# A change to a kernel

A Trainium2 kernel in raw Bass. Each change is traced through the code before it is run; then its result is given, and at the end why.

## The inputs

From the reference program:

~~~python
kernel_name = 'mk_gnn_resnorm_d1_gnn_r8_6ab0a4'
_drawn_inputs = setup_inputs
def setup_inputs(seed: int=0):
    np.random.seed(seed)
    _w = jnp.asarray
    def _rec_inputs():
        import jax
        import jax.numpy as jnp
        _gk = jax.random.key(seed)
        x = -0.0005121 + 1.001 * jax.random.normal(jax.random.fold_in(_gk, 1), (6250, 64), jnp.float32)
        src = jax.random.randint(jax.random.fold_in(_gk, 2), (200000,), 0, 6250, jnp.int32)
        dst = jax.random.randint(jax.random.fold_in(_gk, 3), (200000,), 0, 6250, jnp.int32)
        _o = jnp.argsort(dst, stable=True)
        src = src[_o]
        dst = dst[_o]
        return (x, src, dst)
    x, src, dst = _rec_inputs()
    def _L0_gnn_setup():
        import jax, jax.numpy as jnp
        import numpy as np
        N_NODES = 6250
        N_EDGES = 100000
        IN_CH = 64
        HID = 128
        OUT_CH = 64
        BN_EPS = 1e-05
        key = jax.random.key(seed)
        k = jax.random.split(key, 6)
        x = jax.random.normal(k[0], (N_NODES, IN_CH), dtype=jnp.float32)
        edge_index = jax.random.randint(k[1], (2, N_EDGES), 0, N_NODES, dtype=jnp.int64)
        gamma = jnp.ones((IN_CH,), dtype=jnp.float32)
        beta = jnp.zeros((IN_CH,), dtype=jnp.float32)
        W1 = jax.random.normal(k[2], (2 * IN_CH, HID), dtype=jnp.float32) * 0.05
        b1 = jnp.zeros((HID,), dtype=jnp.float32)
        W2 = jax.random.normal(k[3], (HID, OUT_CH), dtype=jnp.float32) * 0.05
        b2 = jnp.zeros((OUT_CH,), dtype=jnp.float32)
        return {'x': x, 'edge_index': edge_index, 'gamma': gamma, 'beta': beta, 'W1': W1, 'b1': b1, 'W2': W2, 'b2': b2}
    _L0_gnn_all = _L0_gnn_setup()
    _L0_gnn_in = {k: v for k, v in _L0_gnn_all.items() if k in ('gamma', 'beta', 'W1', 'b1', 'W2', 'b2')}
    del _L0_gnn_all
    return {'x': x, 'src': src, 'dst': dst, 'L0_gnn_gamma': _L0_gnn_in['gamma'], 'L0_gnn_beta': _L0_gnn_in['beta'], 'L0_gnn_W1': _L0_gnn_in['W1'], 'L0_gnn_b1': _L0_gnn_in['b1'], 'L0_gnn_W2': _L0_gnn_in['W2'], 'L0_gnn_b2': _L0_gnn_in['b2']}
def setup_inputs(seed=0):
    import zlib
    import numpy as np
    out = dict(_drawn_inputs(seed))
    spreads = {'L0_gnn_gamma': (1.0, 0.2),
     'L0_gnn_beta': (0.0, 0.504),
     'L0_gnn_b1': (0.0, 0.1),
     'L0_gnn_b2': (0.0, 0.1)}
    factors = {}
    for name, (base, spread) in spreads.items():
        noise = np.random.default_rng([zlib.crc32(name.encode()), seed]).standard_normal(out[name].shape)
        drawn = base * np.exp(spread * noise) if base else spread * noise
        out[name] = jnp.asarray(drawn.astype(out[name].dtype))
    for name, factor in factors.items():
        out[name] = (out[name] * factor).astype(out[name].dtype)
    return out
~~~

## The kernel

This version passes the check below. Parts that the changes do not touch are left out, as marked.

~~~python
import concourse.bass as bass
import concourse.mybir as mybir
import numpy as np
from contextlib import ExitStack
def edge_conv_program(nc, x, src, dst, gamma, beta, W1, b1, W2, b2, out):
    f32, i32, bf16 = mybir.dt.float32, mybir.dt.int32, mybir.dt.bfloat16
    ALU, ACT, AX = mybir.AluOpType, mybir.ActivationFunctionType, mybir.AxisListType
    P = 128
    N, C = x.shape
    E = src.shape[0]
    HID = W1.shape[1]
    C1 = C + 1
    TG = 4
    GE = TG * P
    WI = 2
    WE = WI * GE
    SL = 42
    NPC = 3
    SR = SL * NPC
    WB = 7
    NI = -(-E // (2 * WE)) * WI
    NW = -(-(NI // WI) // WB) * WB
    NI = NW * WI
    S = NW * WE
    BASE = (0, E - S)
    TILES = S // P
    SB = 112
    NB = TILES // SB
    PN, TN = 125, N // 125
# ... lines 30 to 36 stand in the diff
    GROUPS = [(w, w + WB) for w in range(0, LB, WB)] + [(LB, NW - 2), (NW - 2, NW)]
    ROWS = 64 + SL
    SCALE = -(2.0 ** 112)
    EPS = 1e-5
    FAR = 1.0e6
# ... lines 42 to 57 stand in the diff
            taken_at += [(k, place)] * fill[k][place]
        tiles += want
    gathered = [k for k in range(NI) if k not in picked]
# ... lines 61 to 67 stand in the diff
    xp_dram = nc.dram_tensor("xp_dram", [N + SL, C], f32, kind="Internal").ap()
    ctx = ExitStack()
    with ctx:
        def sb(name, shape, dt=f32):
            return ctx.enter_context(nc.sbuf_tensor(name, shape, dt))
        def pb(name, shape, dt=f32):
            return ctx.enter_context(nc.psum_tensor(name, shape, dt))
        def sem(name):
            return ctx.enter_context(nc.semaphore(name))
        ident = sb("ident", [P, P])
# ... lines 78 to 82 left out
        slot_row = sb("slot_row", [P, SL])
# ... lines 84 to 86 left out
        zeros_f = sb("zeros_f", [P, C])
        src_t = sb("src_t", [P, 2 * NB * P], i32)
        src_ix = sb("src_ix", [P, NB, SB, 2], i32)
        dst_r = sb("dst_r", [NW, 2, WE + 2], i32)
        win_key = sb("win_key", [NW, 2])
# ... lines 92 to 98 stand in the diff
        first_a = sb("first_a", [1, 2, NW + 1], i32)
        first_o = sb("first_o", [1, 2, NW + 1], i32)
        first_f = sb("first_f", [1, 2, NW + 1])
        span = sb("span", [1, 2, NW])
        order = sb("order", [1, 8])
        in_order = sb("in_order", [1, 1], i32)
        tail_ix = sb("tail_ix", [P, WB], i32)
        tail_f = sb("tail_f", [P, WB])
        tail_far = sb("tail_far", [P, WB])
        xtab = sb("xtab", [P, NPC, TN, C], bf16)
        late = sb("late", [P, TN * C])
# ... lines 110 to 125 left out
        xs = sb("xs", [P, NX, TG, 2, C])
# ... lines 127 to 130 left out
        runmax = sb("runmax", [P, 2, GE])
        rows = sb("rows", [P, 2, TG * 2, C1])
        xwin = sb("xwin", [ROWS, WB, C])
        bias2 = sb("bias2", [ROWS, WB, C])
        y = sb("y", [ROWS, WB, C])
        norm = sb("norm", [ROWS, 5, WB])
# ... lines 137 to 148 left out
        src_b = src_t[0:PN, 0:2 * GE]
        xn = late[:, 0:TN * C].rearrange("p (t c) -> p t c", c=C)
        xg = late[:, 0:2 * GE].rearrange("p (u e) -> p u e", u=2)
        onehot = late[0:SR, 2 * GE:4 * GE].bitcast(bf16).rearrange("p (u h e) -> p u h e", u=2, h=2)
        pick = late[:, 4 * GE:4 * GE + 2 * TG * 2 * SL].rearrange("p (u n s) -> p u n s", u=2, s=SL)
# ... lines 154 to 159 stand in the diff
        src_f = rb[:, :, :].rearrange("p s e -> p (s e)").bitcast(f32)[0:SB, 0:2 * NB * P]\
            .rearrange("p (h b e) -> p h b e", h=2, b=NB)
        last_r = hid[0:NW, :, :, :].rearrange("p a h e -> p a (h e)")
        ps_x = pb("ps_x", [P, GE])
        ps_h = pb("ps_h", [HID, 2, GE])
# ... lines 165 to 175 stand in the diff
        node_keys_ps = ps_k[0:PN, :].bitcast(bf16)
        ps_sum = ps_g[:, 0:C]
        ps_var = ps_g[:, 0:2]
        ps_bias = ps_g[:, 0:1]
        ps_slot = ps_m[0:SR, 0:1]
# ... lines 181 to 190 stand in the diff
        pads_ready = sem("pads_ready")
        src_f_ready, src_ps, src_ix_ready = sem("src_f_ready"), sem("src_ps"), sem("src_ix_ready")
        xt_ps, xt_sb = sem("xt_ps"), sem("xt_sb")
        part_ready, sum_ps, xc_ready, sq_ready, var_ps = sem("part_ready"), sem("sum_ps"), sem("xc_ready"), sem("sq_ready"), sem("var_ps")
        std_in, std_ready, fold_ready, bias_ps, weights_ready = sem("std_in"), sem("std_ready"), sem("fold_ready"), sem("bias_ps"), sem("weights_ready")
        keys_ready, reset_ready, step_ready = sem("keys_ready"), sem("reset_ready"), sem("step_ready")
        last_r_ready, last_ps, last_ready = sem("last_r_ready"), sem("last_ps"), sem("last_ready")
        order_ready, order_ps, flag_ready = sem("order_ready"), sem("order_ps"), sem("flag_ready")
        slot_ps, slot_key_ready = sem("slot_ps"), sem("slot_key_ready")
        firsts_ready, tail_ps, tail_ready = sem("firsts_ready"), sem("tail_ps"), sem("tail_ready")
        a_ps, a_hi, a_rest, a_mid, a_lo = sem("a_ps"), sem("a_hi"), sem("a_rest"), sem("a_mid"), sem("a_lo")
        a_out = [sem(f"a_out{s}") for s in range(NS)]
        keys_out, xp_out = sem("keys_out"), sem("xp_out")
        dve_step = sem("dve_step")
        rows_in = [sem(f"rows_in{u}") for u in range(NX)]
        key_in = [sem(f"key_in{s}") for s in range(NS)]
        rst_in = [sem(f"rst_in{s}") for s in range(NS)]
        aw_in = [sem(f"aw_in{s}") for s in range(NS)]
        xwin_in = sem("xwin_in")
        src_b_in, node_key_ready, node_ps = sem("src_b_in"), sem("node_key_ready"), sem("node_ps")
        oh_ready, segment_ps = sem("oh_ready"), sem("segment_ps")
        distance, onehot_ready, pick_ready = sem("distance"), sem("onehot_ready"), sem("pick_ready")
        x_ps, x_sb = sem("x_ps"), sem("x_sb")
        hid_ps, hid_sb = sem("hid_ps"), sem("hid_sb")
        turn_ps, run_ready = sem("turn_ps"), sem("run_ready")
        rows_sb = sem("rows_sb")
        acc_ps, acc_free = sem("acc_ps"), sem("acc_free")
        end_step, end_sq, end_std, xwin_used = sem("end_step"), sem("end_sq"), sem("end_std"), sem("xwin_used")
        y_ready, y_out, tail_out = sem("y_ready"), sem("y_out"), sem("tail_out")
        g_in, g_pair_in, g_x_ps, g_x_sb = sem("g_in"), sem("g_pair_in"), sem("g_x_ps"), sem("g_x_sb")
        g_hid_ps, g_hid_sb, g_msg_ps, g_msg = sem("g_hid_ps"), sem("g_hid_sb"), sem("g_msg_ps"), sem("g_msg")
        g_col, g_merged, g_block, g_acc_ps, g_acc_sb = sem("g_col"), sem("g_merged"), sem("g_block"), sem("g_acc_ps"), sem("g_acc_sb")
        g_step, g_sq, g_std, g_x_in, g_y, g_out = sem("g_step"), sem("g_sq"), sem("g_std"), sem("g_x_in"), sem("g_y"), sem("g_out")
# ... lines 224 to 237 left out
        def _(sp):
            for h in range(2):
                tiles = src[BASE[h]:BASE[h] + S].rearrange("(b q e) -> q b e", q=SB, e=P)
                sp.dma_start(src_tv[0:SB, h, 0, :], tiles[:, 0, :]).then_inc(src_first, 16)
# ... lines 242 to 245 left out
            sp.dma_start(dst_r[0:1, 0, 1:WE + 2], overlapped(dst, 0, 1, WE + 1, WE)).then_inc(dst_in, 16)
            sp.dma_start(dst_r[1:97, 0, :], overlapped(dst, WE - 1, 96, WE + 2, WE)).then_inc(dst_in, 16)
            sp.dma_start(dst_r[97:NW, 0, :], overlapped(dst, 97 * WE - 1, NW - 97, WE + 2, WE)).then_inc(dst_in, 16)
            sp.dma_start(dst_r[0:96, 1, :], overlapped(dst, E - S - 1, 96, WE + 2, WE)).then_inc(dst_in, 16)
            sp.dma_start(dst_r[96:NW - 1, 1, :], overlapped(dst, E - S + 96 * WE - 1, NW - 97, WE + 2, WE)).then_inc(dst_in, 16)
            sp.dma_start(dst_r[NW - 1:NW, 1, 0:WE + 1], overlapped(dst, E - WE - 1, 1, WE + 1, WE)).then_inc(dst_in, 16)
            for h in range(2):
                tiles = src[BASE[h]:BASE[h] + S].rearrange("(b q e) -> q b e", q=SB, e=P)
                sp.dma_start(src_tv[0:SB, h, 1:NB, :], tiles[:, 1:NB, :]).then_inc(src_in, 16)
            def load_src(m):
                if m > 0:
                    sp.wait_ge(node_key_ready, m)
                for h in range(2):
                    e0 = BASE[h] + picked[m] * GE
                    sp.dma_start(src_b[:, h * GE:(h + 1) * GE],
                                 src[e0:e0 + GE].rearrange("(a e) -> a e", a=1).to_broadcast([PN, GE])).then_inc(src_b_in, 16)
# ... lines 262 to 267 left out
            sp.wait_ge(zeros_ready, 2)
            sp.dma_start(a_dram[N:N + SL, :, :].rearrange("n w c -> n (w c)"), zeros[0:SL, :]).then_inc(keys_out, 16)
            sp.dma_start(xp_dram[N:N + SL, :], zeros_f[0:SL, :]).then_inc(xp_out, 16)
# ... lines 271 to 282 left out
            def load_window(w):
                s = w % NS
                sp.dma_start(kb[0:SR, s, :], keys_dram[w:w + 1, :].to_broadcast([SR, 2 * WE])).then_inc(key_in[s], 16)
# ... lines 286 to 291 left out
            def load_nodes(b):
                if b > 0:
                    sp.wait_ge(xwin_used, b)
                for p in range(WB):
                    for h in range(2):
                        first = sp.value_load(first_o[0:1, h, b * WB + p:b * WB + p + 1], min_val=0, max_val=N)
                        sp.dma_start(xwin[h * 64:h * 64 + SL, p, :], xp_dram[bass.ds(first, SL), :]).then_inc(xwin_in, 16)
            def store_nodes(b):
                sp.wait_ge(y_ready, b + 1)
                for w in range(b * WB, (b + 1) * WB):
                    if w > 0:
                        sp.wait_ge(y_out, 32 * w)
                    for h in range(2):
                        first = sp.value_load(first_o[0:1, h, w:w + 1], min_val=0, max_val=N - SL)
                        sp.dma_start(out[bass.ds(first, SL), :], y[h * 64:h * 64 + SL, w % WB, :]).then_inc(y_out, 16)
            with sp.If(windowed == 1):
# ... lines 308 to 318 left out
                for w in range(NW):
                    sp.wait_ge(run_ready, (w + 1) * WI)
# ... lines 321 to 329 left out
                sp.wait_ge(tail_out, 16 * WB)
# ... lines 331 to 343 left out
        def _(pool):
            pool.memset(ident[:, :], 0.0).then_inc(consts_ready, 1)
# ... lines 346 to 348 left out
            pool.iota(slot_row[:, :], pattern=[[1, SL]], base=1, channel_multiplier=0,
                      allow_small_or_imprecise_dtypes=True).then_inc(consts_ready, 1)
            pool.iota(slot_rep[:, :], pattern=[[1, SL], [0, NPC]], base=1, channel_multiplier=0,
                      allow_small_or_imprecise_dtypes=True).then_inc(consts_ready, 1)
            pool.iota(part_col[:, :], pattern=[[0, 1]], base=0, channel_multiplier=1,
                      allow_small_or_imprecise_dtypes=True).then_inc(consts_ready, 1)
            def gather(g):
                k = gathered[g]
                u = g % NX
                if g >= NX:
# ... lines 359 to 365 stand in the diff
            pool.wait_ge(src_ix_ready, 2)
            for g in range(NX):
                gather(g)
            pool.wait_ge(flag_ready, 1)
            windowed = pool.value_load(in_order[0:1, 0:1], min_val=0, max_val=1)
            with pool.If(windowed == 1):
                pool.wait_ge(src_ix_ready, 5)
                for g in range(NX, len(gathered)):
                    gather(g)
                def scatter(p):
                    pool.indirect_dma_start(out[:, :], bass.IndirectOffsetOnAxis(ap=tail_ix[0:ROWS, p:p + 1], axis=0),
                                            y[:, p, :], None, bounds_check=N - 1, oob_is_err=False).then_inc(tail_out, 16)
                pool.wait_ge(tail_ready, 1)
                pool.wait_ge(y_ready, LB // WB + 1)
                pool.wait_ge(y_out, 32 * LB)
                for p in range(WB - 2):
                    scatter(p)
                pool.wait_ge(y_ready, LB // WB + 2)
                for p in range(WB - 2, WB):
# ... lines 385 to 391 stand in the diff
                    pool.wait_ge(g_in, loaded)
                    for side in range(2):
                        pool.indirect_dma_start(pair[:, side, :], None, x[:, :],
                                                bass.IndirectOffsetOnAxis(ap=pair_ix[:, side:side + 1], axis=0)).then_inc(g_pair_in, 16)
                edge_tiles(pool, edge_tile)
        @block.scalar
        def _(act):
            act.wait_ge(pads_ready, 3)
            act.dma_start(first_a[:, 0, :], bass.AP(tensor=dst.tensor, offset=0, ap=[[0, 1], [WE, NW + 1], [1, 1]]),
                          allow_slow_non_contiguous=True).then_inc(win_in, 16)
            act.dma_start(first_a[:, 1, 0:NW], bass.AP(tensor=dst.tensor, offset=E - S, ap=[[0, 1], [WE, NW], [1, 1]]),
# ... lines 403 to 410 left out
            act.dma_start(b2b[:, :], b2.rearrange("(a c) -> a c", a=1).to_broadcast([P, C])).then_inc(par_in, 16)
# ... lines 412 to 414 left out
            for g in range(XG):
                t0, t1 = g * TG, min(TN, g * TG + TG)
                act.wait_ge(xt_ps, g + 1)
                act.activation(xt[:, t0 * PN:t1 * PN], ps_xt[g % 2][0:C, 0:(t1 - t0) * PN], ACT.Copy).then_inc(xt_sb, 1)
# ... lines 419 to 422 left out
            def split_hi(g):
# ... lines 424 to 427 left out
                act.activation(a_st[0:PN, g % NS, 0:t1 - t0, 0, :],
                               ps_a[g % 3][0:PN, 0:(t1 - t0) * HID].rearrange("p (t c) -> p t c", c=HID), ACT.Copy).then_inc(a_hi, 1)
            def split_mid(g):
                t0, t1 = g * TG, min(TN, g * TG + TG)
                act.wait_ge(a_rest, g + 1)
                act.activation(a_st[0:PN, g % NS, 0:t1 - t0, 1, :],
                               ps_a[g % 3][0:PN, 0:(t1 - t0) * HID].rearrange("p (t c) -> p t c", c=HID), ACT.Copy).then_inc(a_mid, 1)
            def x_piece(g, w):
                t0, t1 = g * TG, min(TN, g * TG + TG)
                if w == 0:
                    act.activation(xtab[0:PN, 0, t0:t1, :], xn[0:PN, t0:t1, :], ACT.Copy).then_inc(x_hi, 1)
                else:
                    act.wait_ge(x_rest, g + 1)
                    act.activation(xtab[0:PN, 1, t0:t1, :], xn[0:PN, t0:t1, :], ACT.Copy).then_inc(x_mid, 1)
# ... lines 442 to 450 left out
            act.activation(down[:, :, :], step[:, :, :], ACT.Relu, scale=-1.0, accum_out=order_col[:, :]).then_inc(order_ready, 1)
            last_v = last_key[:, :, :, :].rearrange("p (w i) t h -> p t w i h", i=WI)
            for n, (i, h) in enumerate(LAST_GROUPS):
                act.wait_ge(last_ps, n + 1)
                act.activation(last_v[:, :, :, i, h], ps_src[n % 2][:, 0:TG * NW].rearrange("p (t w) -> p t w", w=NW),
                               ACT.Copy).then_inc(last_ready, 1)
# ... lines 457 to 461 left out
            act.wait_ge(cols_ready, 1)
# ... lines 463 to 465 left out
            act.wait_ge(cols_ready, 2)
# ... lines 467 to 469 left out
            with act.If(windowed == 1):
                def window_onehot(k):
# ... lines 472 to 475 left out
                    if k >= 2:
                        act.wait_ge(hid_ps, k - 1)
# ... lines 478 to 483 left out
                def norm_square(n, c0, c1):
                    act.wait_ge(end_step, n * ND + 6)
                    if n > 0:
                        act.wait_ge(y_out, 32 * WB * min(n, LB // WB))
                    act.activation(y[:, c0:c1, :], bias2[:, c0:c1, :], ACT.Square).then_inc(end_sq, 1)
                def norm_std(n, c0, c1):
# ... lines 490 to 510 stand in the diff
                            act.wait_ge(turn_ps, k - 1)
                        for h in range(2):
                            act.activation(hid[:, k % 2, h, :], ps_h[:, h, :], ACT.Relu, bias=bias1[:, :]).then_inc(hid_sb, 1)
                    if k in ends:
                        norm_square(*ends[k])
                    if k - 1 in ends:
                        norm_std(*ends[k - 1])
                    if k + 1 < NI:
                        window_onehot(k + 1)
                    if segment < PICKED and k == first_step[segment - 1] + 3:
# ... lines 521 to 524 left out
            with act.Else():
                def edge_tile(i, first):
# ... lines 527 to 531 left out
                    act.activation(xg[0:C, 0, 0:2 * P], ps_x[0:C, 0:2 * P], ACT.Copy).then_inc(g_x_sb, 1)
# ... lines 533 to 535 left out
                def node_block(b, first):
                    act.wait_ge(g_acc_ps, b + 1)
                    act.wait_ge(g_step, b * 6 + 1)
                    act.activation(acc[:, :], ps_acc[:, 0:C1], ACT.Copy).then_inc(g_acc_sb, 1)
# ... lines 540 to 545 left out
        def _(dve):
            done = [0]
            def chain(ins):
                done[0] += 1
                ins.then_inc(dve_step, 1)
                dve.wait_ge(dve_step, done[0])
            dve.memset(dst_r[0:1, 0, 0:1], -1).then_inc(pads_ready, 1)
            dve.memset(dst_r[:, 1, WE + 1:WE + 2], N).then_inc(pads_ready, 1)
# ... lines 554 to 556 left out
            dve.tensor_copy(src_f[:, :, 0, :], src_tv[0:SB, :, 0, :]).then_inc(src_f_ready, 1)
            dve.memset(zeros[:, :], 0.0).then_inc(zeros_ready, 1)
            dve.memset(zeros_f[:, :], 0.0).then_inc(zeros_ready, 1)
            dve.wait_ge(src_ps, 1)
            first_ix = ps_src[0][:, 0:2 * SB].rearrange("p (h q) -> p q h", h=2)
            for q0, q1 in ((0, TG), (TG, SB)):
                dve.tensor_copy(src_ix[:, 0, q0:q1, :], first_ix[:, q0:q1, :]).then_inc(src_ix_ready, 1)
            dve.memset(rows[:, :, :, C:C1], 1.0).then_inc(ones_ready, 1)
# ... lines 565 to 573 stand in the diff
            dve.wait_ge(x_in, 32)
            dve.tensor_reduce(part[0:PN, :], xn[0:PN, :, :].rearrange("p t c -> p c t"), AX.X, ALU.add).then_inc(part_ready, 1)
            dve.wait_ge(src_in, 32)
            dve.tensor_copy(src_f[:, :, 1:NB, :], src_tv[0:SB, :, 1:NB, :]).then_inc(src_f_ready, 1)
            dve.wait_ge(sum_ps, 1)
            dve.scalar_tensor_tensor(xc, ps_sum[0:PN, :].rearrange("p (a c) -> p a c", a=1).to_broadcast([PN, TN, C]), -1.0 / N,
                                     xn[0:PN, :, :], ALU.mult, ALU.add).then_inc(xc_ready, 1)
            dve.wait_ge(dst_in, 96)
            chain(dve.tensor_scalar(win_key[:, :], dst_r[:, :, 1:2].rearrange("w h a -> w (h a)"), -1.0, None, ALU.add))
            chain(dve.memset(win_key[0:1, 0:1], -1.0))
            for h in range(2):
                dve.tensor_scalar(keys[:, h, :], dst_r[:, h, 1:WE + 1], win_key[:, h:h + 1], None, ALU.subtract).then_inc(keys_ready, 1)
            dve.tensor_tensor(step[:, :, :], dst_r[:, :, 1:WE + 2], dst_r[:, :, 0:WE + 1], ALU.subtract).then_inc(step_ready, 1)
            dve.wait_ge(sq_ready, 1)
            dve.tensor_reduce(part_sq[0:PN, :], xc.rearrange("p t c -> p c t"), AX.X, ALU.add).then_inc(part_ready, 1)
            dve.wait_ge(step_ready, 1)
            dve.tensor_scalar(reset[:, :, :], step[:, :, 0:WE], SCALE, None, ALU.mult).then_inc(reset_ready, 1)
# ... lines 591 to 599 left out
            dve.tensor_scalar(bn[:, 1:2], ps_var[:, 0:1], 1.0 / N, EPS, ALU.mult, ALU.add).then_inc(std_in, 1)
# ... lines 601 to 609 left out
            dve.tensor_scalar(w_xs[:, :], w_b[:, :], bn[:, 4:5], None, ALU.mult).then_inc(fold_ready, 1)
# ... lines 611 to 640 left out
            dve.tensor_tensor(bias1[:, :], ps_bias, b1c[:, :], ALU.add).then_inc(weights_ready, 1)
            dve.wait_ge(win_in, 32)
            chain(dve.memset(first_a[:, 0, 0:1], 0))
            chain(dve.tensor_copy(first_f[:, :, :], first_a[:, :, :]))
            chain(dve.tensor_copy(first_o[:, :, :], first_a[:, :, :]))
            chain(dve.tensor_copy(first_o[:, 1, 0:1], first_a[:, 0, NW:NW + 1]))
            chain(dve.tensor_copy(win_pick[:, :], win_key[:, :]))
            chain(dve.tensor_scalar(win_pick[0:1, 1:2], first_f[:, 0, NW:NW + 1], -1.0, None, ALU.add))
            for h in range(2):
                chain(dve.tensor_scalar(last_r[:, h, :], dst_r[:, h, 1:WE + 1], win_pick[:, h:h + 1], None, ALU.subtract))
                dve.scalar_tensor_tensor(last_r[:, h, :], step[:, h, 1:WE + 1], 0.0, last_r[:, h, :], ALU.is_gt, ALU.mult).then_inc(last_r_ready, 1)
# ... lines 652 to 658 stand in the diff
            chain(dve.tensor_scalar(order[:, 4:5], first_f[:, 1, LB - 1:LB], -1.0, float(N - SL), ALU.mult, ALU.add))
            dve.wait_ge(slot_ps, 1)
            dve.tensor_copy(slot_key[0:SR, :], ps_slot).then_inc(slot_key_ready, 1)
            dve.wait_ge(slot_key_ready, 1)
            dve.tensor_scalar(minus_key[0:SR, :], slot_key[0:SR, :], -1.0, None, ALU.mult).then_inc(cols_ready, 1)
            dve.wait_ge(order_ps, 1)
            chain(dve.tensor_scalar(order[:, 5:6], ps_order, -1.0, None, ALU.mult))
            chain(dve.tensor_reduce(order[:, 6:7], order[:, 1:6], AX.X, ALU.min))
            dve.tensor_scalar(in_order[:, :], order[:, 6:7], 0.0, None, ALU.is_ge).then_inc(flag_ready, 1)
            chain(dve.memset(ps_acc[:, :], 0.0))
            dve.wait_ge(tail_ps, 1)
# ... lines 670 to 676 stand in the diff
                dve.wait_ge(a_out[s], 32 * len(range(s, XG, NS)))
            dve.wait_ge(flag_ready, 1)
            windowed = dve.value_load(in_order[0:1, 0:1], min_val=0, max_val=1)
            with dve.If(windowed == 1):
                def take_nodes(m):
                    dve.wait_ge(node_key_ready, m + 1)
                    if m > 0:
                        dve.wait_ge(oh_ready, m * TN)
                    dve.tensor_copy(ps_k[0:PN, :], node_key.bitcast(f32)).then_inc(node_ps, 1)
                    dve.wait_ge(node_ps, m + 1)
                def node_onehot(n):
                    if n % TN == 0:
# ... lines 689 to 700 stand in the diff
                    dve.wait_ge(acc_ps, n + 1)
                    dve.tensor_tensor(bias2[:, c0:c1, :], acc_v[:, c0:c1, C:C1].to_broadcast([ROWS, wn, C]),
# ... lines 703 to 721 stand in the diff
                    dve.wait_ge(end_sq, n + 1)
                    dve.tensor_reduce(norm[:, 2, c0:c1], y[:, c0:c1, :], AX.X, ALU.add).then_inc(end_step, 1)
                def norm_scale(n, c0, c1):
                    wn = c1 - c0
                    dve.wait_ge(end_std, n + 1)
                    dve.reciprocal(norm[:, 4, c0:c1], norm[:, 3, c0:c1]).then_inc(end_step, 1)
                    dve.wait_ge(end_step, n * ND + 8)
                    dve.tensor_tensor(y[:, c0:c1, :], bias2[:, c0:c1, :],
                                      norm[:, 4, c0:c1].rearrange("p (w a) -> p w a", a=1).to_broadcast([ROWS, wn, C]),
                                      ALU.mult).then_inc(y_ready, 1)
                n = done_pe = 0
                for k in range(NI + 2):
                    if k < NI:
                        done_pe += sum(fill[k])
                    upto = min(done_pe + AHEAD, total)
                    j = k - 2
                    if j >= 0:
                        w, i = divmod(j, WI)
                        s = w % NS
                        dve.wait_ge(turn_ps, j + 1)
                        if i == 0:
                            dve.wait_ge(rst_in[s], 32 * (w // NS + 1))
                        if j > 0:
                            dve.wait_ge(run_ready, j)
                        dve.tensor_tensor_scan(runmax[:, j % 2, :], rb[:, s, i * GE:(i + 1) * GE], ps_m[:, :],
                                               runmax[:, (j + 1) % 2, GE - 1:GE], ALU.add, ALU.max).then_inc(run_ready, 1)
                        dve.tensor_tensor(pick[:, j % 2, :, :], slots_v,
                                          last_key[:, j, :, :].rearrange("p t h -> p (t h)")
                                          .rearrange("p (n a) -> p n a", a=1).to_broadcast([P, TG * 2, SL]),
# ... lines 751 to 763 left out
            with dve.Else():
# ... lines 765 to 768 left out
                def edge_tile(i, first):
                    dve.wait_ge(g_in, i * 48 + 48)
                    dve.tensor_scalar(col_row[:, :], dst_row[:, :], 1.0, None, ALU.add).then_inc(g_col, 1)
# ... lines 772 to 781 left out
                def node_block(b, first):
# ... lines 783 to 786 left out
                    dve.scalar_tensor_tensor(res[:, :], b2b[:, :], acc[:, C:C1], acc[:, 0:C], ALU.mult, ALU.add).then_inc(g_step, 1)
                    dve.wait_ge(g_x_in, b * 16 + 16)
                    dve.wait_ge(g_step, n0 + 1)
                    dve.scalar_tensor_tensor(res[:, :], res[:, :], 0.0, xblk[:, :], ALU.max, ALU.add).then_inc(g_step, 1)
                    dve.wait_ge(g_step, n0 + 2)
                    dve.tensor_reduce(nrm[:, 0:1], res[:, :], AX.X, ALU.add).then_inc(g_step, 1)
                    dve.wait_ge(g_step, n0 + 3)
                    dve.tensor_scalar(nrm[:, 1:2], nrm[:, 0:1], 1.0 / C, None, ALU.mult).then_inc(g_step, 1)
# ... lines 795 to 800 left out
                    dve.tensor_scalar(yblk[:, :], cen[:, :], nrm[:, 4:5], None, ALU.mult).then_inc(g_y, 1)
                node_blocks(dve, node_block)
        @block.tensor
        def _(pe):
            pe.wait_ge(consts_ready, 2)
            pe.wait_ge(src_f_ready, 1)
            for h in range(2):
                last = pe.transpose(ps_src[0][:, h * SB:(h + 1) * SB], src_f[:, h, 0, :], ident[0:SB, 0:SB])
            last.then_inc(src_ps, 1)
            pe.wait_ge(x_in, 32)
            for g in range(XG):
# ... lines 812 to 814 left out
                for t in range(t0, t1):
                    last = pe.transpose(ps_xt[g % 2][0:C, (t - t0) * PN:(t - t0 + 1) * PN], xn[0:PN, t, :], ident[0:PN, 0:PN])
# ... lines 817 to 821 left out
            def transpose_src(n):
                b0, b1 = SRC_GROUPS[n]
                for b in range(b0, b1):
                    for h in range(2):
                        c0 = ((b - b0) * 2 + h) * SB
                        last = pe.transpose(ps_src[(n + 1) % 2][:, c0:c0 + SB], src_f[:, h, b, :], ident[0:SB, 0:SB])
                last.then_inc(src_ps, 1)
# ... lines 829 to 833 left out
            for col, of in ((0, part_sq), (1, part)):
                for h in range(2):
                    last = pe.matmul(ps_var[h * C:(h + 1) * C, col:col + 1], of[0:PN, :], ones[0:PN, 0:1], start=True, stop=True)
            last.then_inc(var_ps, 1)
# ... lines 838 to 842 left out
            for g in range(XG):
# ... lines 844 to 846 left out
                for t in range(t0, t1):
                    last = pe.matmul(ps_a[g % 3][0:PN, (t - t0) * HID:(t - t0 + 1) * HID], xt[:, t * PN:(t + 1) * PN], w_ab[:, :],
                                     start=True, stop=True)
                last.then_inc(a_ps, 1)
# ... lines 851 to 854 left out
            for n, (i, h) in enumerate(LAST_GROUPS):
# ... lines 856 to 858 left out
                for t in range(TG):
                    e0 = (i * TG + t) * P
                    last = pe.transpose(ps_src[n % 2][:, t * NW:(t + 1) * NW], last_r[:, h, e0:e0 + P], ident[0:NW, 0:NW])
                last.then_inc(last_ps, 1)
            pe.wait_ge(order_ready, 1)
            pe.matmul(ps_order, order_col[:, :], ones[0:NW, 0:1], start=True, stop=True).then_inc(order_ps, 1)
            pe.wait_ge(slot_key_ready, 1)
            pe.matmul(ps_tail[0:64, :], ones[0:1, 0:64], first_f[:, 0, LB:NW + 1], start=True, stop=True)
            pe.matmul(ps_tail[64:ROWS, :], ones[0:1, 0:SL], first_f[:, 1, LB:NW + 1], start=True, stop=True).then_inc(tail_ps, 1)
# ... lines 868 to 874 left out
            with pe.If(windowed == 1):
                def select(n):
                    t = n % TN
                    pe.wait_ge(oh_ready, n + 1)
                    for w in range(NPC):
                        for h in range(2):
                            last = pe.matmul(ps_g[h * C:(h + 1) * C, :], xtab[0:PN, w, t, :], oh[0:PN, n % NOH, h * GE:(h + 1) * GE],
                                             start=(t == 0 and w == 0), stop=(t == TN - 1 and w == NPC - 1))
                    if t == TN - 1:
                        last.then_inc(segment_ps, 1)
                n = 0
                def select_some(k, place):
                    nonlocal n
# ... lines 888 to 901 stand in the diff
                        if j > 0:
                            pe.wait_ge(run_ready, j)
                        for h in range(2):
# ... lines 905 to 921 stand in the diff
                        pe.wait_ge(onehot_ready, k + 1)
                        if i == 0:
# ... lines 924 to 934 stand in the diff
                        w, i = divmod(j, WI)
                        p = w % WB
                        pe.wait_ge(rows_sb, j + 1)
                        pe.wait_ge(pick_ready, j + 1)
                        group = [g for g, (w0, w1) in enumerate(GROUPS) if w0 <= w < w1][0]
                        if group > 0 and j == GROUPS[group][0] * WI:
                            pe.wait_ge(acc_free, group)
                        for t in range(TG):
                            for h in range(2):
                                last = pe.matmul(ps_acc[h * 64:h * 64 + SL, p * C1:(p + 1) * C1], pick[:, j % 2, t * 2 + h, :],
                                                 rows[:, j % 2, t * 2 + h, :], start=(i == 0 and t == 0),
                                                 stop=(i == WI - 1 and t == TG - 1))
                        if j == GROUPS[group][1] * WI - 1:
                            last.then_inc(acc_ps, 1)
                    select_some(k, 3)
            with pe.Else():
                def edge_tile(i, first):
                    gathered = pe.to_reg(i * 32 + 32)
                    pe.wait_ge(consts_ready, 4)
                    pe.wait_ge(g_pair_in, gathered)
                    for side in range(2):
                        last = pe.transpose(ps_x[0:C, side * P:(side + 1) * P], pair[:, side, :], ident[:, :])
                    last.then_inc(g_x_ps, 1)
                    pe.wait_ge(g_x_sb, i + 1)
                    pe.matmul(ps_h[:, 0, 0:P], w_xs[0:C, :], xg[0:C, 0, 0:P], start=True, stop=False)
                    pe.matmul(ps_h[:, 0, 0:P], w_ab[:, :], xg[0:C, 0, P:2 * P], start=False, stop=True).then_inc(g_hid_ps, 1)
# ... lines 961 to 963 left out
                def node_block(b, first):
                    pe.wait_ge(g_acc_sb, b + 1)
                    pe.wait_ge(g_block, b + 1)
                    pe.transpose(ps_acc[:, 0:C1], msg[:, :], ident[0:C1, 0:C1]).then_inc(g_acc_ps, 1)
                node_blocks(pe, node_block)
_INS = ["x", "src", "dst", "L0_gnn_gamma", "L0_gnn_beta", "L0_gnn_W1", "L0_gnn_b1", "L0_gnn_W2", "L0_gnn_b2"]
def kernel(**inputs):
# ... lines 971 to 974 left out
    for name in _INS:
        a = np.ascontiguousarray(inputs[name])
        arrays[f"in_{name}"] = a
        args.append(nc.dram_tensor(f"in_{name}", a.shape, mybir.dt.from_np(a.dtype), kind="ExternalInput").ap())
# ... lines 979 to 982 left out
~~~

## The check

Each version is built for the chip and then run in the instruction-level simulator with its race detector on. The run must end, and the outputs must be finite and agree with the reference within bounds. A version can fail by a data race, a semaphore race, a deadlock, NaN or inf, wrong values, a read of memory that it has not written, or a refusal by the build. The simulator fills memory that was never written with NaN and refuses most reads of bytes that still belong to an earlier tile.

## Change 1, to the kernel above

~~~diff
--- before.py
+++ after.py
@@ -30,7 +30,8 @@
     XG = -(-TN // TG)
     NOH = 10
     AHEAD = 2
-    PICKED = 24
+    PICKED = 26
+    REST = 8
     NX = 12
     NS = 4
     LB = NW - WB
@@ -42,16 +43,16 @@
     GT = -(-E // P)
     ND = 8
     assert C == 64 and HID == P and S <= E < 2 * S and TILES == NB * SB and N == PN * TN and NW <= P
-    assert E - S >= 1 and SB % TG == 0 and PICKED * TN % NOH == 0
+    assert E - S >= 1 and 2 * S - E >= GE and SB % TG == 0 and PICKED * TN % NOH == 0
     total = PICKED * TN
     picked, fill, tiles, taken_at = [], [], 0, []
     for k in range(NI):
         if tiles == (len(picked) + 1) * TN:
-            picked.append(k)
-        want = total * max(k - 1, 0) // (NI - 3) - tiles
+            picked.append(k + 1)
+        want = total * max(k - 1, 0) // (NI - REST) - tiles
         want = max(0, min(want, 8, (len(picked) + 1) * TN - tiles, total - tiles))
-        if k in picked:
-            fill.append([0] + [(want + 2 - q) // 3 for q in range(3)])
+        if k + 1 in picked:
+            fill.append([0, 0, (want + 1) // 2, want // 2])
         else:
             fill.append([(want + 3 - q) // 4 for q in range(4)])
         for place in range(4):
@@ -61,7 +62,11 @@
     ends = {w1 * WI + 2: (n, w0 % WB, w0 % WB + w1 - w0) for n, (w0, w1) in enumerate(GROUPS)}
     last_end = ends.pop(NI + 2)
     first_step = [0] + [k + 1 for k in picked]
-    assert len(picked) == PICKED and tiles == total
+    assert len(picked) == PICKED and tiles == total and picked[-1] < NI
+    def sides(k):
+        return 1 if k == 0 else 2
+    def landed(g):
+        return sum(16 * TG * sides(gathered[q]) for q in range(g % NX, g + 1, NX))
     keys_dram = nc.dram_tensor("keys_dram", [NW, 2 * WE], bf16, kind="Internal").ap()
     reset_dram = nc.dram_tensor("reset_dram", [NW, 2 * WE], bf16, kind="Internal").ap()
     a_dram = nc.dram_tensor("a_dram", [N + SL, NPC, HID], bf16, kind="Internal").ap()
@@ -92,7 +97,7 @@
         win_pick = sb("win_pick", [NW, 2])
         keys = sb("keys", [NW, 2, WE], bf16)
         reset = sb("reset", [NW, 2, WE], bf16)
-        step = sb("step", [NW, 2, WE + 1])
+        step_t = sb("step_t", [P, 2, WE + 1])
         order_col = sb("order_col", [NW, 1])
         down = sb("down", [NW, 2, WE + 1], bf16)
         last_key = sb("last_key", [P, NI, TG, 2])
@@ -154,6 +159,8 @@
         node_key = best[0:PN, 0:GE].bitcast(bf16)
         a_st = oh[:, :, :].rearrange("p n e -> p (n e)")[:, 0:NS * TG * NPC * HID]\
             .rearrange("p (s t w c) -> p s t w c", s=NS, t=TG, w=NPC)
+        step = step_t[0:NW, :, :]
+        sums = step_t[:, :, :].rearrange("p h e -> p (h e)")[0:ROWS, 0:WB * C].rearrange("p (w c) -> p w c", c=C)
         res, cen = part[:, :], part_sq[:, :]
         xt = best[0:C, 0:N]
         xc = kb[:, :, :].rearrange("p s e -> p (s e)").bitcast(f32)[0:PN, 0:TN * C].rearrange("p (t c) -> p t c", c=C)
@@ -165,11 +172,10 @@
         ps_m = pb("ps_m", [P, GE])
         ps_acc = pb("ps_acc", [P, GE])
         ps_g = pb("ps_g", [P, GE])
-        ps_c = pb("ps_c", [P, GE])
+        ps_r = pb("ps_r", [P, GE])
         ps_k = pb("ps_k", [P, GE])
         acc_v = ps_acc[0:ROWS, 0:WB * C1].rearrange("p (w c) -> p w c", c=C1)
-        slots_ps = ps_c[:, 0:SL]
-        slots_v = slots_ps.rearrange("p (a n) -> p a n", a=1).to_broadcast([P, TG * 2, SL])
+        slots_v = slot_row[:, :].rearrange("p (a n) -> p a n", a=1).to_broadcast([P, TG * 2, SL])
         ps_xt = [ps_x, ps_k]
         ps_a = [ps_x, ps_m, ps_k]
         ps_order = ps_acc[0:1, 0:1]
@@ -181,10 +187,9 @@
         ps_tail = ps_m[0:ROWS, 0:WB + 1]
         ps_src = [ps_h[:, 0, :], ps_h[:, 1, :]]
         SRC_GROUPS = [(1, 3), (3, 5), (5, NB)]
-        sum_v = ps_c[0:ROWS, GE - WB * C:GE].rearrange("p (w c) -> p w c", c=C)
         LAST_GROUPS = [(i, h) for i in range(WI) for h in range(2)]
         consts_ready, ones_ready, zeros_ready = sem("consts_ready"), sem("ones_ready"), sem("zeros_ready")
-        slots_ready, cols_ready = sem("slots_ready"), sem("cols_ready")
+        cols_ready = sem("cols_ready")
         x_hi, x_rest, x_mid, x_lo = sem("x_hi"), sem("x_rest"), sem("x_mid"), sem("x_lo")
         src_first, src_in, dst_in, x_in = sem("src_first"), sem("src_in"), sem("dst_in"), sem("x_in")
         win_in, par_in = sem("win_in"), sem("par_in")
@@ -359,7 +364,7 @@
                     pool.wait_ge(x_ps, g - NX + 1)
                 b, q = divmod(k * TG, SB)
                 for t in range(TG):
-                    for h in range(2):
+                    for h in range(sides(k)):
                         pool.indirect_dma_start(xs[:, u, t, h, :], None, x[:, :],
                                                 bass.IndirectOffsetOnAxis(ap=src_ix[:, b, q + t, h:h + 1], axis=0))\
                             .then_inc(rows_in[u], 16)
@@ -385,7 +390,7 @@
                     scatter(p)
             with pool.Else():
                 for u in range(NX):
-                    pool.wait_ge(rows_in[u], TG * 32)
+                    pool.wait_ge(rows_in[u], landed(u))
                 def edge_tile(i, first):
                     loaded = pool.to_reg(i * 48 + 48)
                     pool.wait_ge(src_ix_ready, 2)
@@ -490,21 +495,24 @@
                     act.wait_ge(end_step, n * ND + 7)
                     act.activation(norm[:, 3, c0:c1], norm[:, 2, c0:c1], ACT.Sqrt, bias=eps_col[0:ROWS, :], scale=1.0 / C).then_inc(end_std, 1)
                 window_onehot(0)
+                act.wait_ge(x_ps, 1)
+                act.activation(xg[:, 0, :], ps_x[:, :], ACT.Copy).then_inc(x_sb, 1)
                 segment = 1
                 for k in range(NI + 2):
-                    if k < NI:
-                        if k in picked:
-                            act.wait_ge(segment_ps, picked.index(k) + 1)
-                        else:
-                            act.wait_ge(x_ps, gathered.index(k) + 1)
-                        if k >= 2:
-                            act.wait_ge(hid_ps, k - 1)
-                        act.activation(xg[:, k % 2, :], ps_g[:, :] if k in picked else ps_x[:, :], ACT.Copy).then_inc(x_sb, 1)
+                    if k + 1 in picked:
+                        act.wait_ge(segment_ps, picked.index(k + 1) + 1)
+                        act.wait_ge(hid_ps, k)
+                        act.activation(xg[:, (k + 1) % 2, :], ps_g[:, :], ACT.Copy).then_inc(x_sb, 1)
                     j = k - 2
                     if j >= 0:
                         act.wait_ge(turn_ps, j + 2)
-                        act.activation(rows[:, j % 2, :, 0:C], ps_x[:, :].rearrange("p (t c) -> p t c", c=C),
+                        act.activation(rows[:, j % 2, :, 0:C], ps_r[:, :].rearrange("p (t c) -> p t c", c=C),
                                        ACT.Copy).then_inc(rows_sb, 1)
+                    if k + 1 in gathered:
+                        act.wait_ge(x_ps, gathered.index(k + 1) + 1)
+                        if k >= 1:
+                            act.wait_ge(hid_ps, k)
+                        act.activation(xg[:, (k + 1) % 2, :], ps_x[:, :], ACT.Copy).then_inc(x_sb, 1)
                     if k < NI:
                         act.wait_ge(hid_ps, k + 1)
                         if k >= 2:
@@ -565,9 +573,9 @@
             dve.memset(eps_col[:, :], EPS).then_inc(ones_ready, 1)
             dve.memset(runmax[:, 1, GE - 1:GE], SCALE).then_inc(ones_ready, 1)
             dve.memset(xwin[:, :, :], 0.0).then_inc(zeros_ready, 1)
+            dve.memset(xs[:, 0, :, 1, :], 0.0).then_inc(zeros_ready, 1)
             dve.sem_inc(g_merged, 1)
             dve.wait_ge(consts_ready, 5)
-            dve.tensor_copy(slots_ps, slot_row[:, :]).then_inc(slots_ready, 1)
             dve.tensor_scalar(node0[:, :], part_col[:, :], -float(TN), 0.5, ALU.mult, ALU.add).then_inc(cols_ready, 1)
             chain(dve.tensor_scalar(upper[:, :], part_col[:, :], 64.0, -64.0, ALU.is_ge, ALU.mult))
             chain(dve.tensor_tensor(slot0[:, :], part_col[:, :], upper[:, :], ALU.add))
@@ -652,7 +660,7 @@
             chain(dve.tensor_tensor(span[:, :, :], first_f[:, :, 1:NW + 1], first_f[:, :, 0:NW], ALU.subtract))
             chain(dve.tensor_reduce(order[:, 0:1], span[:, :, :].rearrange("a h w -> a (h w)"), AX.X, ALU.max))
             chain(dve.tensor_scalar(order[:, 1:2], order[:, 0:1], -1.0, float(SL - 1), ALU.mult, ALU.add))
-            chain(dve.tensor_scalar(order[:, 0:1], dst_r[0:1, 1, 0:1], -1.0, -1.0, ALU.mult, ALU.add))
+            chain(dve.tensor_scalar(order[:, 0:1], dst_r[0:1, 1, GE:GE + 1], -1.0, -1.0, ALU.mult, ALU.add))
             chain(dve.tensor_tensor(order[:, 2:3], order[:, 0:1], first_f[:, 0, NW:NW + 1], ALU.add))
             chain(dve.tensor_scalar(order[:, 0:1], first_f[:, 0, LB - 1:LB], -1.0, -float(SL), ALU.mult, ALU.add))
             chain(dve.tensor_tensor(order[:, 3:4], order[:, 0:1], first_f[:, 0, NW:NW + 1], ALU.add))
@@ -670,7 +678,6 @@
             chain(dve.tensor_scalar(tail_f[0:ROWS, :], ps_tail[:, 0:WB], slot0[0:ROWS, :], None, ALU.add))
             chain(dve.tensor_tensor(tail_far[0:ROWS, :], tail_f[0:ROWS, :], ps_tail[:, 1:WB + 1], ALU.is_ge))
             dve.scalar_tensor_tensor(tail_ix[0:ROWS, :], tail_far[0:ROWS, :], FAR, tail_f[0:ROWS, :], ALU.mult, ALU.add).then_inc(tail_ready, 1)
-            dve.wait_ge(slots_ready, 1)
             dve.wait_ge(last_ready, len(LAST_GROUPS))
             dve.wait_ge(x_lo, XG)
             for s in range(NS):
@@ -689,12 +696,7 @@
                         take_nodes(n // TN)
                     if n >= NOH:
                         step, place = taken_at[n - NOH]
-                        if place < 2:
-                            dve.wait_ge(turn_ps, max(step, 1))
-                        elif step + 1 in gathered:
-                            dve.wait_ge(x_ps, gathered.index(step + 1) + 1)
-                        else:
-                            dve.wait_ge(turn_ps, step + 1)
+                        dve.wait_ge(turn_ps, step if place < 2 else step + 1)
                     dve.tensor_scalar(oh[0:PN, n % NOH, :], node_keys_ps, n % TN + 0.5, None, ALU.is_equal).then_inc(oh_ready, 1)
                 def norm_sum(n, c0, c1):
                     wn = c1 - c0
@@ -703,19 +705,19 @@
                                       b2b[0:ROWS, :].rearrange("p (a c) -> p a c", a=1).to_broadcast([ROWS, wn, C]),
                                       ALU.mult).then_inc(end_step, 1)
                     dve.wait_ge(end_step, n * ND + 1)
-                    dve.tensor_tensor(sum_v[:, c0:c1, :], acc_v[:, c0:c1, 0:C], bias2[:, c0:c1, :], ALU.add).then_inc(end_step, 1)
+                    dve.tensor_tensor(sums[:, c0:c1, :], acc_v[:, c0:c1, 0:C], bias2[:, c0:c1, :], ALU.add).then_inc(end_step, 1)
                     dve.wait_ge(end_step, n * ND + 2)
                     dve.sem_inc(acc_free, 1)
                     dve.wait_ge(xwin_in, 32 * WB * min(n + 1, NW // WB))
-                    dve.scalar_tensor_tensor(sum_v[:, c0:c1, :], sum_v[:, c0:c1, :], 0.0, xwin[:, c0:c1, :], ALU.max, ALU.add)\
+                    dve.scalar_tensor_tensor(sums[:, c0:c1, :], sums[:, c0:c1, :], 0.0, xwin[:, c0:c1, :], ALU.max, ALU.add)\
                         .then_inc(end_step, 1)
                     dve.wait_ge(end_step, n * ND + 3)
                     dve.sem_inc(xwin_used, 1)
-                    dve.tensor_reduce(norm[:, 0, c0:c1], sum_v[:, c0:c1, :], AX.X, ALU.add).then_inc(end_step, 1)
+                    dve.tensor_reduce(norm[:, 0, c0:c1], sums[:, c0:c1, :], AX.X, ALU.add).then_inc(end_step, 1)
                     dve.wait_ge(end_step, n * ND + 4)
                     dve.tensor_scalar(norm[:, 1, c0:c1], norm[:, 0, c0:c1], 1.0 / C, None, ALU.mult).then_inc(end_step, 1)
                     dve.wait_ge(end_step, n * ND + 5)
-                    dve.tensor_tensor(bias2[:, c0:c1, :], sum_v[:, c0:c1, :],
+                    dve.tensor_tensor(bias2[:, c0:c1, :], sums[:, c0:c1, :],
                                       norm[:, 1, c0:c1].rearrange("p (w a) -> p w a", a=1).to_broadcast([ROWS, wn, C]),
                                       ALU.subtract).then_inc(end_step, 1)
                 def norm_var(n, c0, c1):
@@ -888,14 +890,16 @@
                     for _ in range(fill[k][place] if k < NI else 0):
                         select(n)
                         n += 1
+                def rows_across(k):
+                    g = gathered.index(k)
+                    pe.wait_ge(rows_in[g % NX], landed(g))
+                    for t in range(TG):
+                        last = pe.transpose(ps_x[:, t * P:(t + 1) * P], xs[:, g % NX, t, :, :].rearrange("p h c -> p (h c)"), ident[:, :])
+                    last.then_inc(x_ps, 1)
+                pe.wait_ge(zeros_ready, 4)
+                rows_across(0)
                 for k in range(NI + 2):
-                    if k < NI and k not in picked:
-                        g = gathered.index(k)
-                        pe.wait_ge(rows_in[g % NX], (TG * 32) * (g // NX + 1))
-                        for t in range(TG):
-                            last = pe.transpose(ps_x[:, t * P:(t + 1) * P], xs[:, g % NX, t, :, :].rearrange("p h c -> p (h c)"), ident[:, :])
-                        last.then_inc(x_ps, 1)
-                        select_some(k, 0)
+                    select_some(k, 0)
                     j = k - 1
                     if 0 <= j < NI:
                         pe.wait_ge(hid_sb, 2 * (j + 1))
@@ -905,17 +909,17 @@
                             last = pe.matmul(ps_m[h * C:(h + 1) * C, :], w2[:, :], hid[:, j % 2, h, :], start=True, stop=True)
                         if j == 0:
                             last.then_inc(turn_ps, 1)
-                    if k in picked:
-                        pe.wait_ge(x_sb, k + 1)
                     select_some(k, 1)
                     j = k - 2
                     if j >= 0:
                         pe.wait_ge(run_ready, j + 1)
-                        if k < NI:
-                            pe.wait_ge(x_sb, k + 1)
                         for t in range(TG):
-                            last = pe.transpose(ps_x[:, t * P:(t + 1) * P], runmax[:, j % 2, t * P:(t + 1) * P], ident[:, :])
+                            last = pe.transpose(ps_r[:, t * P:(t + 1) * P], runmax[:, j % 2, t * P:(t + 1) * P], ident[:, :])
                         last.then_inc(turn_ps, 1)
+                    if k < NI:
+                        pe.wait_ge(x_sb, k + 1)
+                    if k + 1 in gathered:
+                        rows_across(k + 1)
                     if k < NI:
                         w, i = divmod(k, WI)
                         s = w % NS
@@ -924,11 +928,12 @@
                             pe.wait_ge(aw_in[s], 32 * (w // NS + 1))
                         for h in range(2):
                             pe.matmul(ps_h[:, h, :], aw[:, s, h, :], onehot[:, k % 2, h, :], start=True, stop=False)
-                        pe.wait_ge(x_sb, k + 1)
                         for h in range(2):
                             last = pe.matmul(ps_h[:, h, :], w_xs[h * C:(h + 1) * C, :], xg[h * C:(h + 1) * C, k % 2, :],
                                              start=False, stop=True)
                         last.then_inc(hid_ps, 1)
+                    if k + 1 in picked:
+                        pe.wait_ge(x_sb, k + 2)
                     select_some(k, 2)
                     j = k - 2
                     if j >= 0:
~~~

### Trace

1. The hunks in order.
- PICKED goes 24 to 26, and REST = 8 is added.
- The plan now picks `k + 1`, divides by `NI - REST`, and gives picked steps `[0, 0, a, b]`. One assert is added on 2S-E.
- `sides` and `landed` are added for the `rows_in` counts.
- `step` becomes a view of `step_t`, and `sums` is a second view of it.
- Bank `ps_c` becomes `ps_r`. `slots_v` now reads SBUF `slot_row`, and `slots_ready` is dropped.
- Pool gathers one side for step 0, and the Else wait follows `landed`.
- ScalarE copies the x of step k+1 into `xg` during step k, and reads rows from `ps_r`.
- DVE memsets `xs[:, 0, :, 1, :]`. `order[:, 0:1]` reads `dst_r[0:1, 1, GE:GE + 1]`.
- `node_onehot` waits only on `turn_ps`.
- The norm code uses `sums`.
- PE gets `rows_across`, moves transposes to `ps_r`, and moves the `x_sb` waits.

2. Constants. E=200000, GE=512, WE=1024. NI = 98*2 = 196, NW = 98, S = 100352, BASE[1] = 99648. TN=50, total=1300, NI-REST=188. 2S-E = 704 >= 512, and 1300 % 10 = 0, so the asserts on those terms hold.

3. Does zeroed x for side 1 of step 0 spoil values? Those 512 edges are 99648..100159, all below S, so side 0 covers them. The new test needs dst[S] > dst[99648+511], since `dst_r[0,1,j]` holds dst[E-S-1+j]. Nodes taken by side 1 start at dst[S], so their segments begin after the false edges and the scan resets there. With 192 sorted edges between, about 6 nodes at 32 edges each, the flag should stay 1. `win_pick` makes keys of earlier nodes non-positive, and slots start at 1. Closed.

4. Who writes `xs` slot 0, side 1, before its read? The DVE memset makes the fourth `zeros_ready`, and PE has `pe.wait_ge(zeros_ready, 4)` before `rows_across(0)`. The gather of g=12 waits `x_ps` >= 1, which follows that read. `landed(0)` = 64, `landed(1)` = 128, `landed(12)` = 64+128 = 192, matching 16 per gather. Closed.

5. `sums` over `step`: 448 floats on 106 partitions inside 2050. ScalarE's last read of `step` gives `order_ready`, then `order_ps`, then the flag, and DVE passes those before writing `sums`. Closed. PSUM: x, h (2), m, acc, g, r, k make 8 banks, as before.

6. The plan by hand. want = 1300*(k-1)//188 - tiles, capped at 8 and at the segment end.
- k=0,1: 0. k=2: 6. k=3: 13-6 = 7. The totals then run 20, 27, 34, 41, and 48 at k=8.
- k=9: 55-48 = 7, capped by 50-48 to 2; tiles = 50.
- k=10: tiles == 50, so `picked.append(11)`. want = 62-50 = 12, capped to 8. Since k+1 is picked, fill[10] = [0, 0, 4, 4]: tiles 50..53 in place 2 and 54..57 in place 3.
- k=11: want = 69-58 = 11, capped to 8. Step 12 is not picked, so fill[11] = [2, 2, 2, 2]: tiles 58, 59 in place 0 and 60, 61 in place 1.

7. `turn_ps` values. At k=1 PE increments once for j=0 after the `w2` matmuls. Each k >= 2 increments once, on the `ps_r` transposes, after `select_some(k, 0)` and `select_some(k, 1)`. So before the transposes of step k the count is k-1, and after them it is k. A tile of place 0 or 1 waits for `step`; steps 0 and 1 hold no tiles, so that value always follows the select. Slot reuse is therefore safe against overwriting.

8. Can that wait block itself? The line is `dve.wait_ge(turn_ps, step if place < 2 else step + 1)` on `taken_at[n - NOH]`, NOH=10. An ordinary middle step: start s, previous fill 7 as [2, 2, 2, 1]. Tile s+3 in place 1 reuses tile s-7, place 0 of the previous step, so the wait is for k-1, already issued. Tile s+2 goes further back. No cycle there.

9. The step after the first handover. Tile 60 needs `oh[60 % 10]`, last used by tile 50. `taken_at[50]` = (10, 2), so DVE waits `turn_ps` >= 11. The count reaches 11 only by the transposes of PE step 11. Before them PE executes `select_some(11, 1)`, whose `select(60)` does `pe.wait_ge(oh_ready, 61)`. `oh_ready` 61 is the increment of tile 60's `tensor_scalar`, behind the DVE wait. Each waits on the other. Tile 61 with tile 51 is the same.

10. Does AHEAD or the unseen placing of the calls (lines 751-763 are left out) open the cycle? Wherever DVE calls `node_onehot(60)`, it waits for 11, and no other printed line increments `turn_ps`. Issuing it earlier changes nothing. The former code handled place >= 2 with `x_ps` of step+1, signalled before place 0 of the next step. Now the `x_ps` for the next step is issued before place 2 of the same step and was replaced by `turn_ps`, which comes two select places later than the old signal.

11. Could PE reach the transposes some other way? The Trainium skill's TensorE page lets only weight loads be pulled ahead, while matmuls start and complete in program order. A semaphore wait at `select(60)` therefore holds the later transposes. The stall needs the windowed branch, which step 3 expects on this data.

12. Remaining places. Copy into `xg` slot (k+1)%2 waits `hid_ps` >= k, the last reader of that slot being step k-1. `ps_x` is rewritten only after `x_sb` >= k+1. `ps_g` is restarted in place 2 only after `x_sb` >= k+2; in step 10 that is 12, supplied by ScalarE's segment copy at k=10, which needs `hid_ps` >= 10, issued in step 9. All close.

13. Weighing. The values, PSUM count and buffer aliases hold on the printed lines. The one fault is the circular wait at tile 60 in step 11, fixed by program order and met on every schedule of the windowed branch. The forecast is a deadlock between VectorE on `turn_ps` >= 11 and TensorE on `oh_ready` >= 61.

Verdict before the run: it deadlocks (chance of passing: 4 in 100).

### Result

The version deadlocked.

~~~text
DeadlockException: Deadlock detected!
simulate(): machine quiescent with 46 timeline(s) still parked — deadlock:
  core 0 I-13438: parked on SemWait { wait: SyncWait { sync_type: semaphore, id: 193, ant_name: Some("turn_ps"), wait_mode: sem_ge_imm, wait_value: Some(11), wait_reg: None }, receive_overhead_ns: 8 }
  core 0 I-16547: parked on SemWait { wait: SyncWait { sync_type: semaphore, id: 193, ant_name: Some("turn_ps"), wait_mode: sem_ge_imm, wait_value: Some(11), wait_reg: None }, receive_overhead_ns: 7 }
  core 0 I-21372: parked on SemWait { wait: SyncWait { sync_type: semaphore, id: 184, ant_name: Some("oh_ready"), wait_mode: sem_ge_imm, wait_value: Some(61), wait_reg: None }, receive_overhead_ns: 29 }
[cut]
~~~

## Trying a fix

Step 9 found it: the `turn_ps` 11 waits are VectorE's one-hot reuse, the `oh_ready` 61 wait TensorE's tile 60; the message is cut. The new `turn_ps` wait line is the fault. Reuse needs a signal from the old tile's own select, whatever its place.

~~~diff
--- before.py
+++ after.py
@@ -214,5 +214,5 @@
         xwin_in = sem("xwin_in")
         src_b_in, node_key_ready, node_ps = sem("src_b_in"), sem("node_key_ready"), sem("node_ps")
-        oh_ready, segment_ps = sem("oh_ready"), sem("segment_ps")
+        oh_ready, segment_ps, oh_used = sem("oh_ready"), sem("segment_ps"), sem("oh_used")
         distance, onehot_ready, pick_ready = sem("distance"), sem("onehot_ready"), sem("pick_ready")
         x_ps, x_sb = sem("x_ps"), sem("x_sb")
@@ -696,6 +696,9 @@
                         take_nodes(n // TN)
                     if n >= NOH:
-                        step, place = taken_at[n - NOH]
-                        dve.wait_ge(turn_ps, step if place < 2 else step + 1)
+                        old = n - NOH
+                        if old % TN == TN - 1:
+                            dve.wait_ge(segment_ps, old // TN + 1)
+                        else:
+                            dve.wait_ge(oh_used, old - old // TN + 1)
                     dve.tensor_scalar(oh[0:PN, n % NOH, :], node_keys_ps, n % TN + 0.5, None, ALU.is_equal).then_inc(oh_ready, 1)
                 def norm_sum(n, c0, c1):
@@ -885,4 +888,6 @@
                     if t == TN - 1:
                         last.then_inc(segment_ps, 1)
+                    else:
+                        last.then_inc(oh_used, 1)
                 n = 0
                 def select_some(k, place):
~~~

Tile 60 now waits for `oh_used` 50, raised by the select of tile 50 in step 10, before `select(60)`. Steps hold at most 8 tiles and `NOH` is 10, so reuse reaches back at least one step and needs no later VectorE work. Each segment's last select raises `segment_ps` alone, and the counts allow for that. The added semaphore replaces the dropped `slots_ready`. The left-out lines, and a race behind the deadlock, remain the risk; passing is likely. Chance of passing: 80 in 100.

The patched version passed the check.

The run confirms that the deadlock is gone; the patched version was not run on a chip. The patch cures it: reuse waits for the old tile's select. Of the change it replaces only the one-hot wait line; the new plan and the rest of the change stand. Three readings are wrong. Only one wait on 11 is VectorE's: the other is likely ScalarE's `act.wait_ge(turn_ps, j + 2)`. The "new `turn_ps` wait line" is not the fault alone: the former `else` asked for `step + 1` too. Reuse does not need the old tile's own select to signal in every place: it reaches back at least one step, so for places 0 and 1 the wait on `turn_ps` for `step` follows that select and is raised before the consumer.

## Why change 1 failed

The rule comes from the code: a wait is circular when its increment stands, in program order, behind a consumer that needs what the waiter supplies only after that wait. The new plan set this off together with the wait line, since the picked step 11 would have sent the former code to `dve.wait_ge(turn_ps, step + 1)` as well.

The former plan protected these lines. A picked step had nothing in place 0 and at most 3 tiles in place 1. Those reused the slots of tiles 8 to 10 before the step's first tile, while the step before had at most 4 tiles in places 2 and 3.

The patched wait is enough because, by the Trainium skill's TensorE page, matmuls complete in program order, so an increment on a select's last matmul follows that select's earlier reads of the slot. A chip would hang too, by the debugging page's unsatisfiable waits (not run).

The trace in hindsight. The forecast was right. Step 9 decided it, on step 6's plan, which recounts correctly. Step 10 is false where it says "The former code handled place >= 2 with `x_ps` of step+1": that branch ran only for `step + 1 in gathered`, and step 11 is picked. The placing of the DVE calls is left out; the result settles that it opened no way round. Step 1 is false where it says the plan "gives picked steps `[0, 0, a, b]`": the line tests `k + 1 in picked`, so the step before the picked one gets that fill, as step 6 then has it. Step 3's reset rests partly on left-out lines; the patched version's pass bears out its values on these inputs.

To carry over. When a change moves the uses of ring slots or the signal that frees them, find the next reuse of each slot and check that the awaited increment follows the old use and does not stand behind the consumer that needs the refilled slot.
